# Value half of the up-projection weights from block 3 on: scaled and split to fp16 on ScalarE and VectorE, then turned by DMA transpose instead of TensorE

A Trainium2 kernel in raw Bass, reviewed for correctness before it was run.

## The reference

~~~python
import numpy as np
import jax
import jax.numpy as jnp
def _softmax(x, axis=-1):
    return jax.nn.softmax(x, axis=axis)
def _gelu(x):
    return jax.nn.gelu(x, approximate=True)
def _silu(x):
    return jax.nn.silu(x)
def _sigmoid(x):
    return jax.nn.sigmoid(x)
def _layernorm(x, axis=-1, eps=1e-05):
    m = jnp.mean(x, axis=axis, keepdims=True)
    v = jnp.var(x, axis=axis, keepdims=True)
    return (x - m) / jnp.sqrt(v + eps)
def _scatter_add(tgt, idx, src, axis=0):
    return tgt.at[idx].add(src)
def _segment_sum(src, seg, n):
    return jax.ops.segment_sum(src, seg, n)
kernel_name = 'mk_cond_seq_d2_seqx_r2_607cf9'
def setup_inputs(seed: int=0):
    np.random.seed(seed)
    _w = jnp.asarray
    def _rec_inputs():
        import jax
        import jax.numpy as jnp
        _rk = jax.random.key(seed)
        x = -0.0003929 + 0.9999 * jax.random.normal(jax.random.fold_in(_rk, 1), (4, 1024, 512), jnp.float32)
        _lenS = 1024 - jax.random.randint(jax.random.fold_in(_rk, 7), (4,), 0, max(1, 1024 // 4) + 1, jnp.int32)
        _lenS2 = 1024 - jax.random.randint(jax.random.fold_in(_rk, 8), (4,), 0, max(1, 1024 // 4) + 1, jnp.int32)
        cond_256 = -0.0209273 + 1.04763 * jax.random.normal(jax.random.fold_in(_rk, 11), (4, 128), jnp.float32)
        return (x, cond_256)
    x, cond_256 = _rec_inputs()
    def _L0_cond_setup():
        import jax, jax.numpy as jnp
        import numpy as np
        EPS = 1e-06
        def act_quant(x):
            scale = 127.0 / jnp.clip(jnp.max(jnp.abs(x), axis=-1, keepdims=True), 1e-05, None)
            return jnp.clip(jnp.round(x * scale), -128.0, 127.0) / scale
        def weight_quant(w):
            scale = 1.0 / jnp.clip(jnp.mean(jnp.abs(w)), 1e-05, None)
            return jnp.clip(jnp.round(w * scale), -1.0, 1.0) / scale
        key = jax.random.key(seed)
        k0, k1, k2, k3, k4 = jax.random.split(key, 5)
        B, S, D, FF, C = (4, 2048, 512, 2048, 128)
        return {'x': jax.random.normal(k0, (B, S, D), jnp.float32), 'cond': jax.random.normal(k1, (B, C), jnp.float32), 'norm_w': jax.random.normal(k2, (D, C), jnp.float32) * 0.02, 'up_w': jax.random.normal(k3, (2 * FF, D), jnp.float32) * 0.02, 'down_w': jax.random.normal(k4, (D, FF), jnp.float32) * 0.02}
    _L0_cond_all = _L0_cond_setup()
    _L0_cond_in = {k: v for k, v in _L0_cond_all.items() if k in ('norm_w', 'up_w', 'down_w')}
    del _L0_cond_all
    def _L1_cond_setup():
        import jax, jax.numpy as jnp
        import numpy as np
        DIM = 512
        BN = 128
        H = 128
        DELTA_SCALE = 0.1
        key = jax.random.key(seed)
        ks = jax.random.split(key, 10)
        B, L = (16, 1024)
        def init(k, shape, fan_in):
            bound = 1.0 / np.sqrt(fan_in)
            return jax.random.uniform(k, shape, jnp.float32, -bound, bound)
        return {'x': jax.random.normal(ks[0], (B, L, DIM), jnp.float32), 'h_lang': jax.random.normal(ks[1], (B, H), jnp.float32), 'Wd': init(ks[2], (BN, DIM), DIM), 'bd': init(ks[3], (BN,), DIM), 'Wu': init(ks[4], (DIM, BN), BN), 'bu': init(ks[5], (DIM,), BN), 'Wdd': init(ks[6], (BN * DIM, H), H), 'bdd': init(ks[7], (BN * DIM,), H), 'Wdu': init(ks[8], (DIM * BN, H), H), 'bdu': init(ks[9], (DIM * BN,), H)}
    _L1_cond_all = _L1_cond_setup()
    _L1_cond_in = {k: v for k, v in _L1_cond_all.items() if k in ('Wd', 'bd', 'Wu', 'bu', 'Wdd', 'bdd', 'Wdu', 'bdu')}
    del _L1_cond_all
    return {'x': x, 'cond_256': cond_256, 'L0_cond_norm_w': _L0_cond_in['norm_w'], 'L0_cond_up_w': _L0_cond_in['up_w'], 'L0_cond_down_w': _L0_cond_in['down_w'], 'L1_cond_Wd': _L1_cond_in['Wd'], 'L1_cond_bd': _L1_cond_in['bd'], 'L1_cond_Wu': _L1_cond_in['Wu'], 'L1_cond_bu': _L1_cond_in['bu'], 'L1_cond_Wdd': _L1_cond_in['Wdd'], 'L1_cond_bdd': _L1_cond_in['bdd'], 'L1_cond_Wdu': _L1_cond_in['Wdu'], 'L1_cond_bdu': _L1_cond_in['bdu']}
def reference(x, cond_256, L0_cond_norm_w, L0_cond_up_w, L0_cond_down_w, L1_cond_Wd, L1_cond_bd, L1_cond_Wu, L1_cond_bu, L1_cond_Wdd, L1_cond_bdd, L1_cond_Wdu, L1_cond_bdu):
    import jax
    import jax.numpy as jnp
    def _L0_cond_ref(x, cond, norm_w, up_w, down_w):
        import jax, jax.numpy as jnp
        import numpy as np
        EPS = 1e-06
        def act_quant(x):
            scale = 127.0 / jnp.clip(jnp.max(jnp.abs(x), axis=-1, keepdims=True), 1e-05, None)
            return jnp.clip(jnp.round(x * scale), -128.0, 127.0) / scale
        def weight_quant(w):
            scale = 1.0 / jnp.clip(jnp.mean(jnp.abs(w)), 1e-05, None)
            return jnp.clip(jnp.round(w * scale), -1.0, 1.0) / scale
        scale = cond @ norm_w.T + 1.0
        ms = jnp.mean(x * x, axis=-1, keepdims=True)
        h = x * (scale[:, None, :] * jax.lax.rsqrt(ms + EPS))
        u = h @ up_w.T
        val, gate = jnp.split(u, 2, axis=-1)
        h = val * jax.nn.gelu(gate, approximate=False)
        hq = h + jax.lax.stop_gradient(act_quant(h) - h)
        wq = down_w + jax.lax.stop_gradient(weight_quant(down_w) - down_w)
        y = hq @ wq.T
        return y + x
    def _L1_cond_ref(x, h_lang, Wd, bd, Wu, bu, Wdd, bdd, Wdu, bdu):
        import jax, jax.numpy as jnp
        import numpy as np
        DIM = 512
        BN = 128
        H = 128
        DELTA_SCALE = 0.1
        B, L, D = x.shape
        dWd = ((h_lang @ Wdd.T + bdd) * DELTA_SCALE).reshape(B, BN, D)
        dWu = ((h_lang @ Wdu.T + bdu) * DELTA_SCALE).reshape(B, D, BN)
        Wd_b = Wd + dWd
        Wu_b = Wu + dWu
        down = jax.nn.relu(jnp.einsum('bld,bnd->bln', x, Wd_b) + bd)
        up = jnp.einsum('bln,bdn->bld', down, Wu_b) + bu
        return x + up
    x = _L0_cond_ref(x, cond_256, L0_cond_norm_w, L0_cond_up_w, L0_cond_down_w)
    x = _L1_cond_ref(x, cond_256, L1_cond_Wd, L1_cond_bd, L1_cond_Wu, L1_cond_bu, L1_cond_Wdd, L1_cond_bdd, L1_cond_Wdu, L1_cond_bdu)
    return x
_drawn_inputs = setup_inputs
def setup_inputs(seed=0):
    import zlib
    import numpy as np
    out = dict(_drawn_inputs(seed))
    spreads = {}
    factors = {'L1_cond_bd': 5.009}
    for name, (base, spread) in spreads.items():
        noise = np.random.default_rng([zlib.crc32(name.encode()), seed]).standard_normal(out[name].shape)
        drawn = base * np.exp(spread * noise) if base else spread * noise
        out[name] = jnp.asarray(drawn.astype(out[name].dtype))
    for name, factor in factors.items():
        out[name] = (out[name] * factor).astype(out[name].dtype)
    return out
~~~

## The kernel before

This version passed the check below.

Parts that the change does not touch are left out, as marked.

~~~python
from contextlib import ExitStack
import concourse.bass as bass
from concourse import mybir
F32 = mybir.dt.float32
F32R = mybir.dt.float32r
F16 = mybir.dt.float16
BF16 = mybir.dt.bfloat16
F8 = mybir.dt.float8e4
I32 = mybir.dt.int32
ALU = mybir.AluOpType
ACT = mybir.ActivationFunctionType
AX = mybir.AxisListType
P = 128
ROUND = 1.5 * 2.0 ** 23
DELTA_SCALE = 0.1
EPS = 1e-6
X_BITS = 9
EXPONENT = 0x7F800000
ONE_EXPONENT = 2.0 ** 23
W_BITS = 14
def conditioned_block(nc, x, cond, norm_w, up_w, down_w, Wd, bd, Wu, bu, Wdd, bdd, Wdu, bdu, out):
    NB, L, D = x.shape
    C = cond.shape[1]
    FF = down_w.shape[1]
    BN = Wd.shape[0]
    N = NB * L
    CH = 512
    NCH = N // CH
    TT = CH // P
    KD = D // P
    FT = FF // P
    HB = C // 32
    GROUPS = 16
    UNITS, NAT, NATT = 128, 3, 5
# ... lines 35 to 37 left out
    x1_dram = nc.dram_tensor("x1_scratch", (N, D), F32, kind="Internal").ap()
    delta_dram = nc.dram_tensor("delta_scratch", (GROUPS, P, 512), F32, kind="Internal").ap()
# ... lines 40 to 42 left out
    with ExitStack() as ctx:
        def sb(name, shape, dt):
            return ctx.enter_context(nc.sbuf_tensor(name, shape, dt))
        def sem(name):
            return ctx.enter_context(nc.semaphore(name))
# ... lines 48 to 99 left out
        with (nc.sbuf_tensor("delta_reg", [P, NAT + NATT, 1024], F32) as delta_reg,
              nc.sbuf_tensor("w_hi", [P, KD, 2 * FF], F16) as w_hi,
              nc.sbuf_tensor("w_lo", [P, KD, 2 * FF], F16) as w_lo):
# ... lines 103 to 111 left out
        with nc.sbuf_tensor("x1T", [P, 2, KD, CH], F32) as x1T:
# ... lines 113 to 119 left out
        bank = [ctx.enter_context(nc.psum_tensor(f"bank{i}", [P, 512], F32)) for i in range(8)]
        GATE, VAL = [bank[0], bank[1]], [bank[2], bank[3]]
        Y, HY, TA, TB = bank[4:8]
        def upn(jj, i):
            o = (jj % 3) * 1024 + i * 512
            return qreg[:, o:o + 512]
        def piece(p):
            o = 3072 + (p % 2) * 512
            return qreg[:, o:o + 512]
        def piece_q(p):
            return xr[:, 0, :].bitcast(BF16)[:, (p % 2) * 512:(p % 2 + 1) * 512]
        def down_rows(dt):
            o = (4, 8, 12, 8)[dt]
            return h[:, o:o + 4, :].rearrange("p a b -> p (a b)")
        base = [s_bc[:, :], xr[:, 0, :], piece(0), piece(1)]
        def w_bank(jj):
            return (VAL[1], GATE[1]) if jj == 1 else (Y, TB)
        def x_bank(k):
            return (GATE[1], TA, VAL[0], HY)[k]
        x1_buf = [xn[:, :, :], x_split[:, 0, :].rearrange("p (t d) -> p t d", t=TT), h[:, 8:12, :], h[:, 12:16, :]]
        out_buf = [out_own[:, 0, :, :], out_own[:, 1, :, :], h[:, 0:4, :], h[:, 4:8, :]]
        RING = 4
        delta_d = delta_reg[:, 0:2, :].rearrange("p s e -> p (s e)").rearrange("p (b d) -> p b d", b=NB)
        delta_u = delta_reg[:, 2:4, :].rearrange("p s e -> p (s e)").rearrange("p (k b n) -> p k b n", k=KD, b=NB)
        x1_bank = [GATE[0], VAL[0], GATE[1], VAL[1]]
        up_bank = [HY, TB, Y, TA]
        x1_order = (1, 2, 3, 0)
        cond_rep = xr[0:NB, 0, :]
        ident_ready, consts_ready = sem("ident_ready"), sem("consts_ready")
        small_in, base_in, cond_in = sem("small_in"), sem("base_in"), sem("cond_in")
        setup_pe, setup_act, setup_dve = (sem(n) for n in ("setup_pe", "setup_act", "setup_dve"))
        max_turned, max_found, max_spread = sem("max_turned"), sem("max_found"), sem("max_spread")
        desc_done, cond_spread, cond_turned, cond_copied, cond_ready, sc_copied = (sem(n) for n in ("desc_done", "cond_spread", "cond_turned", "cond_copied", "cond_ready", "sc_copied"))
        nat_in = [sem(f"nat_in{t}") for t in range(NAT)]
        upn_in = [sem(f"upn_in{i}") for i in range(3)]
        w_squared, w_expd, w_scaled, w1_scaled, w_turned = sem("w_squared"), sem("w_expd"), sem("w_scaled"), sem("w1_scaled"), sem("w_turned")
        w_hi_done, w_lo_done = sem("w_hi_done"), sem("w_lo_done")
        rows_in = [sem(f"rows_in{i}") for i in range(4)]
        rows_summed = sem("rows_summed")
        piece_in = [sem(f"piece_in{i}") for i in range(2)]
        piece_biased, piece_quant, mean_step, base_done = (sem(n) for n in (
            "piece_biased", "piece_quant", "mean_step", "base_done"))
        x0_in = [sem(f"x0_in{t}") for t in range(TT)]
        x_in, x_squared, ms_done, x_rstd, x_scaled = sem("x_in"), sem("x_squared"), sem("ms_done"), sem("x_rstd"), sem("x_scaled")
        x2_squared, x2_scaled = sem("x2_squared"), sem("x2_scaled")
        ta_full, ta_freed, x_hi_done, x_lo_done, x_turned = (sem(n) for n in (
            "ta_full", "ta_freed", "x_hi_done", "x_lo_done", "x_turned"))
        gate_full, val_full, gelu_done, h_done, abs_done, max_done = (sem(n) for n in (
            "gate_full", "val_full", "gelu_done", "h_done", "abs_done", "max_done"))
        absrun_turned, max_read, scale_step, s_turned, s_bc_done = (sem(n) for n in (
            "absrun_turned", "max_read", "scale_step", "s_turned", "s_bc_done"))
        h_scaled, q_done = sem("h_scaled"), sem("q_done")
        nat_turned, delta_mm, stage_full, stage_free = (sem(n) for n in (
# ... lines 173 to 186 left out
        TA_BASE = KD
        TA_SC = TA_BASE + 2
        TA_MEAN = TA_SC + 1
        TA_PIECE = TA_MEAN + 1
# ... lines 191 to 230 left out
        def _(sp):
            def load_x(c):
                if c == 1:
                    sp.wait_ge(ta_full, KD)
                else:
                    sp.wait_ge(x_turned, 32 * TT * (c - 1))
                sp.dma_start(xn[:, :, :], rows(xt, c)).then_inc(x_in, 16)
            def turn_x(n, t):
                cols = slice(t * P, (t + 1) * P)
                sp.wait_ge(x_hi_done, KD + TT * (n - 1) + t + 1)
                sp.dma_start(xh[:, n % 2, :, cols], xn_hi[:, t, :], transpose=True).then_inc(x_turned, 16)
                sp.wait_ge(x_lo_done, TT * (n - 1) + t + 1)
                sp.dma_start(xl[:, n % 2, :, cols], xn_lo[:, t, :], transpose=True).then_inc(x_turned, 16)
            def load_up(jj):
                if jj >= 3:
                    sp.wait_ge(w_turned, 2 * (jj - 2))
                for i in range(2):
                    r = (jj + FT * i) * P
                    sp.dma_start(upn(jj, i), up_w[r:r + P, :]).then_inc(upn_in[jj % 3], 16)
            def load_rows(dt):
                if dt == 3:
                    sp.wait_ge(rows_summed, 4)
                sp.dma_start(down_rows(dt), down_w[dt * P:(dt + 1) * P, :]).then_inc(rows_in[dt], 16)
            def load_pieces(i):
                for p in (2 * i, 2 * i + 1):
                    if i == 0 and p == 0:
                        sp.wait_ge(ta_full, TA_BASE + 2)
                    if i > 0:
                        sp.wait_ge(piece_quant, 4 * (i - 1) + 3 + p % 2)
                    dt, fb = p // 4, p % 4
                    sp.dma_start(piece(p), down_w[dt * P:(dt + 1) * P, fb * 512:(fb + 1) * 512]).then_inc(piece_in[p % 2], 16)
            def load_nat(u):
                m, t = u // 4, u % 4
                src = (Wdd, Wdu)[m % 2].rearrange("(a u p e) h -> u p a (e h)", a=2, p=P, e=4)[4 * (m // 2) + t]
                if u >= NAT:
                    sp.wait_ge(nat_turned, u - NAT + 1)
                sp.dma_start(nat[:, u % NAT, :, :], src).then_inc(nat_in[u % NAT], 16)
            def store_stage(m):
                sp.wait_ge(stage_full, m // 2 + 2)
# ... lines 270 to 305 left out
            def run(c, par, b):
                first, last = is_first(c), b is None
                for j in range(FT):
# ... lines 309 to 311 left out
                        load_rows(2)
                    if not last and j == (0 if first else 1):
                        load_x(c + 1)
                    if not last:
                        for t in turns_in(c, j):
                            turn_x(c + 1, t)
                    if last and j == 4:
                        sp.wait_ge(x_turned, 32 * TT * c)
                        load_x1(0)
                        sp.wait_ge(val_full, FT * c)
                        load_x1(1)
                    if first and j == 4:
                        load_rows(3)
                    for i in pairs_in(c, j, -1):
                        load_pieces(i)
                    if first and j == 11:
                        for u in range(NAT):
                            load_nat(u)
                    for u in units_at(c, j):
                        if u + NAT < UNITS:
                            load_nat(u + NAT)
                    if not first:
                        if j in (7, 8):
                            load_xr(c - 1, j - 7)
                        if 10 <= j < 10 + TT:
                            store_x1(c - 1, j - 10)
                        if j in (11, 12):
                            load_xr(c - 1, j - 9)
                    for m in batch_at(c, j):
                        if m % 2 == 1:
                            store_stage(m)
# ... lines 343 to 426 left out
        def _(act):
# ... lines 428 to 434 left out
            def x_hi_first(k):
                if k == 0:
                    act.wait_ge(sc_copied, 1)
                act.wait_ge(ta_full, k + 1)
                act.activation(xh[:, 0, k, :], x_bank(k)[:, :], ACT.Copy, scale=sc_now[:, k:k + 1]).then_inc(x_hi_done, 1)
            def x_high(n, t):
                act.wait_ge(x_scaled, TT * n + t)
                if t == 0 and n > 1:
                    act.wait_ge(x_turned, 32 * TT * (n - 1))
                act.activation(xn_hi[:, t, :], xn[:, t, :], ACT.Copy).then_inc(x_hi_done, 1)
            def copy_row(b):
                act.wait_ge(ta_full, ta_row(b) + 1)
                if b > 0:
                    act.wait_ge(x_scaled, TT * 2 * b - 1)
                act.activation(sc_row[:, :], TA[:, :], ACT.Copy).then_inc(ta_freed, 1)
            def w_square(jj):
                act.wait_ge(upn_in[jj % 3], 32 * (jj // 3 + 1))
                for i in range(2):
                    m = 2 * jj + i
                    if m > 0:
                        act.wait_ge(w_squared, m)
                    act.activation(xr[:, 1, :], upn(jj, i), ACT.Square, accum_out=wss[:, m:m + 1]).then_inc(w_squared, 1)
            def w_hi_half(jj, halves=range(2)):
                for p in halves:
                    i = 1 - p
                    m, ft = 2 * jj + p, jj + FT * i
                    act.wait_ge(w_turned, m + 1)
                    act.activation(w_hi[:, :, ft * P:(ft + 1) * P],
                                   w_bank(jj)[i][:, :].rearrange("p (k f) -> p k f", k=KD), ACT.Copy).then_inc(w_hi_done, 1)
            def copy_pieces(i):
                dt, f0 = i // 2, 8 * (i % 2)
                act.wait_ge(ta_full, TA_PIECE + i + 1)
                act.activation(wqT[:, f0:f0 + 8, dt * P:(dt + 1) * P],
                               TA[:, :].bitcast(BF16).rearrange("p (f d) -> p f d", f=8), ACT.Copy, saturate=False).then_inc(ta_freed, 1)
            def round_pair(c, k0):
                for k in (k0, k0 + 1):
                    act.wait_ge(h_scaled, FT * c + k + 1)
                    act.activation(h[:, k, :], h[:, k, :], ACT.Copy, bias=ROUND).then_inc(round_added, 1)
                for k in (k0, k0 + 1):
                    act.wait_ge(round_added, FT * c + k + 1)
                    act.activation(q[:, k, :], h[:, k, :], ACT.Copy, bias=-ROUND).then_inc(q_done, 1)
            def copy_scales(c):
                act.wait_ge(s_turned, c + 1)
                act.activation(s_bc[:, :], TB[:, :], ACT.Copy).then_inc(s_bc_done, 1)
            def bias_pieces(i):
                for p in (2 * i, 2 * i + 1):
                    act.wait_ge(piece_in[p % 2], 16 * (p // 2 + 1))
                    if p == 0:
                        act.wait_ge(mean_step, 3)
                    act.activation(piece(p), piece(p), ACT.Copy, scale=wtot[:, 2:3], bias=ROUND).then_inc(piece_biased, 1)
            def read_sums(m):
                act.wait_ge(delta_mm, m + 2)
                act.wait_ge(stage_free, 16 * (m // 2 + 1))
                act.activation(stage[:, :], HY[:, :], ACT.Copy).then_inc(stage_full, 1)
            def run(c, par, b):
                first, last = is_first(c), b is None
                for j in range(FT):
# ... lines 492 to 497 left out
                    act.activation(g[:, j % 2, :], GATE[j % 2][:, :], ACT.Gelu,
                                   scale=desc[:, 2 * j + 1:2 * j + 2]).then_inc(gelu_done, 1)
                    if first and j == 0:
                        w_square(3)
# ... lines 502 to 536 left out
            act.wait_ge(setup_pe, 1)
            act.activation(g[:, 1, :], GATE[0][:, :], ACT.Copy).then_inc(setup_act, 1)
            for t in (0, 1, 3):
                square_x(0, 0, t)
            w_square(0)
            act.wait_ge(x_rstd, 2)
            act.activation(xn[:, 2, :], xn[:, 2, :], ACT.Copy, scale=rstd[:, 2:3]).then_inc(x2_scaled, 1)
            w_square(1)
            x_hi_first(0)
# ... lines 546 to 549 left out
            for i in (1, 0):
                act.wait_ge(w_expd, 6)
                act.activation(upn(1, i), upn(1, i), ACT.Copy, scale=winv[:, 2 + i:3 + i]).then_inc(w1_scaled, 1)
            w_square(2)
            w_hi_half(1)
            chunks(run)
            def copy_x1(c, par, slices=range(KD)):
                for k in slices:
                    act.wait_ge(x1_turned, KD * c + k + 1)
                    act.activation(x1T[:, par, k, :], x1_bank[k][:, :], ACT.Copy).then_inc(x1T_done, 1)
            def relu_down(c, bank):
                act.wait_ge(down_full, c + 1)
                act.activation(down_f32[:, c, :], bank[:, :], ACT.Relu, bias=bdc[:, 0:1]).then_inc(relu_done, 1)
            def copy_x1_high(c, par):
                if c > 2:
                    act.wait_ge(down_full, c - 1)
                for i, k in enumerate(x1_order):
                    act.wait_ge(x1_turned, KD * c + i + 1)
                    act.activation(x1_hi[:, par, k, :], x1_bank[k][:, :], ACT.Copy).then_inc(x1T_done, 1)
            def relu_halves(c, par):
                act.wait_ge(down_full, c + 1)
# ... lines 571 to 575 left out
                for cols in relu_pieces(c):
                    for half in (down_hi, down_f32):
                        act.activation(half[:, par, cols], x1_bank[0][:, cols], ACT.Relu, bias=bdc[:, 0:1]).then_inc(relu_done, 1)
            def round_tiles(m0, m1):
                for m in range(m0, m1):
                    k = 2 * m + 1
                    act.wait_ge(h_scaled, FT * (NCH - 1) + k + 1)
                    act.activation(h[:, k, :], h[:, k, :], ACT.Copy, bias=ROUND).then_inc(round_added, 1)
                    act.wait_ge(round_added, FT * (NCH - 1) + m + 1)
                    act.activation(q[:, k, :], h[:, k, :], ACT.Copy, bias=-ROUND).then_inc(q_done_act, 1)
            act.wait_ge(bd_in, 16)
            copy_x1(0, 0)
# ... lines 588 to 597 left out
                relu_halves(c, c % 2)
        @block.vector
        def _(dve):
            def w_exponents(jj):
                a, b = 2 * jj, 2 * jj + 2
                dve.wait_ge(w_squared, 2 * jj + 2)
                dve.tensor_scalar(wexp[:, a:b], wss[:, a:b].bitcast(I32), 24, 23,
                                  ALU.logical_shift_right, ALU.logical_shift_left).then_inc(w_expd, 1)
                dve.wait_ge(w_expd, 3 * jj + 1)
                dve.tensor_scalar(winv[:, a:b].bitcast(I32), wexp[:, a:b], -1.0, (190.0 + W_BITS) * ONE_EXPONENT,
                                  ALU.mult, ALU.add).then_inc(w_expd, 1)
                dve.tensor_scalar(desc[:, a:b].bitcast(I32), wexp[:, a:b], 1.0, (64.0 - W_BITS) * ONE_EXPONENT,
                                  ALU.mult, ALU.add).then_inc(w_expd, 1)
                dve.wait_ge(w_expd, 3 * jj + 3)
            def w_scale(jj, halves=range(2)):
                for i in (1 - p for p in halves):
                    m = 2 * jj + i
                    dve.tensor_scalar(upn(jj, i), upn(jj, i), winv[:, m:m + 1], None, ALU.mult).then_inc(w_scaled, 1)
            def scale_descales(a, b):
                dve.tensor_scalar(desc[:, a:b], desc[:, a:b], pow2[:, 0:1], 2.0 ** -X_BITS, ALU.mult, ALU.mult).then_inc(desc_done, 1)
            def w_lo_half(jj, halves=range(2)):
                for p in halves:
                    i = 1 - p
                    m, ft = 2 * jj + p, jj + FT * i
                    cols = slice(ft * P, (ft + 1) * P)
                    dve.wait_ge(w_hi_done, m + 1)
                    dve.tensor_tensor(w_lo[:, :, cols], w_bank(jj)[i][:, :].rearrange("p (k f) -> p k f", k=KD),
                                      w_hi[:, :, cols], ALU.subtract).then_inc(w_lo_done, 1)
            def mean_square(n):
                dve.wait_ge(x_squared, TT * (n + 1) - 1)
                dve.tensor_scalar(ss[:, :], ss[:, :], 1.0 / D, EPS, ALU.mult, ALU.add).then_inc(ms_done, 1)
            def x_lo_first(k):
                if k == 0:
                    dve.wait_ge(sc_copied, 1)
                dve.wait_ge(x_hi_done, k + 1)
                dve.scalar_tensor_tensor(xl[:, 0, k, :], x_bank(k)[:, :], sc_now[:, k:k + 1], xh[:, 0, k, :],
                                         ALU.mult, ALU.subtract).then_inc(ta_freed, 1)
            def scale_x(n, t, b):
                if t == 0:
                    dve.wait_ge(x_rstd, n + 2)
                    dve.wait_ge(ta_freed, ta_row(b) + 1)
                dve.scalar_tensor_tensor(xn[:, t, :], xn[:, t, :], rstd[:, t:t + 1], sc_row[:, :],
                                         ALU.mult, ALU.mult).then_inc(x_scaled, 1)
            def x_lower(n, t):
                dve.wait_ge(x_hi_done, KD + TT * (n - 1) + t + 1)
                dve.tensor_tensor(xn_lo[:, t, :], xn[:, t, :], xn_hi[:, t, :], ALU.subtract).then_inc(x_lo_done, 1)
            def finish_max(c):
                dve.wait_ge(absrun_turned, c + 1)
# ... lines 646 to 650 left out
                dve.wait_ge(scale_step, 4 * c + 2)
                dve.tensor_scalar(s4[:, :], rs[:, :], 127.0, None, ALU.mult).then_inc(scale_step, 1)
                dve.tensor_scalar(fy[:, :], mc[:, :], wtot[:, 3:4], None, ALU.mult).then_inc(scale_step, 1)
            def quantise(c, k0):
                if k0 == 0:
                    dve.wait_ge(s_bc_done, c + 1)
                for k in (k0, k0 + 1):
                    dve.tensor_tensor(h[:, k, :], h[:, k, :], s_bc[:, :], ALU.mult).then_inc(h_scaled, 1)
            def quant_pieces(i):
                for p in (2 * i, 2 * i + 1):
# ... lines 661 to 664 left out
                for p in (2 * i, 2 * i + 1):
                    dve.wait_ge(piece_quant, 4 * i + 1 + p % 2)
                    dve.tensor_scalar(piece_q(p), piece(p), ROUND, None, ALU.subtract).then_inc(piece_quant, 1)
            def turn_nat(u):
                t = u % NATT
                dve.wait_ge(nat_in[u % NAT], 16 * (u // NAT + 1))
                if u >= NATT:
                    dve.wait_ge(delta_mm, (u - NATT) // 4 + 2)
                for kk in range(2):
                    last = dve.transpose(natT[:, t, kk, :, :].rearrange("p a (r e) -> p e a r", e=4), nat[:, u % NAT, kk, :])
# ... lines 675 to 683 left out
            def layer_of_batch(b):
                if b == 0:
                    for i, (turned, base_w, w) in enumerate(((HY, base_wd, wd_first), (TB, base_wu, wu_first))):
                        dve.wait_ge(delta_turned, i + 1)
                        dve.scalar_tensor_tensor(w[:, :], turned[:, :], DELTA_SCALE, base_w[:, :],
                                                 ALU.mult, ALU.add).then_inc(layers_ready, 1)
                    return
                for i, (turned, base_w, hi, lo) in enumerate((
# ... lines 692 to 694 left out
                    if b + i > 1:
                        dve.wait_ge(layers_split, 2 * (b - 1) + i)
                    dve.scalar_tensor_tensor(s_bc[:, :], turned, DELTA_SCALE, base_w, ALU.mult, ALU.add).then_inc(layers_ready, 1)
                    dve.wait_ge(layers_ready, 2 * b + i + 1)
                    dve.tensor_copy(hi, s_bc[:, :]).then_inc(layers_hi, 1)
                    dve.wait_ge(layers_hi, 2 * (b - 1) + i + 1)
                    if i == 0:
                        dve.tensor_tensor(lo, s_bc[:, :], hi, ALU.subtract).then_inc(layers_split, 1)
                    else:
                        dve.tensor_tensor(lo, s_bc[:, :].rearrange("p (k n) -> p k n", k=KD),
                                          hi.rearrange("p (k n) -> p k n", k=KD), ALU.subtract).then_inc(layers_split, 1)
            def x1_lower(c, par):
                for i, k in enumerate(x1_order):
                    dve.wait_ge(x1T_done, KD * c + i + 1)
                    dve.tensor_tensor(x1_lo[:, par, k, :], x1_bank[k][:, :], x1_hi[:, par, k, :], ALU.subtract).then_inc(x1_split, 1)
            def down_lower(c, par):
                for i, cols in enumerate(relu_pieces(c)):
# ... lines 712 to 807 left out
            dve.wait_ge(x_squared, 2)
            dve.tensor_scalar(ss[:, 0:2], ss[:, 0:2], 1.0 / D, EPS, ALU.mult, ALU.add).then_inc(ms_done, 1)
            dve.wait_ge(setup_pe, 2)
            dve.tensor_scalar(sc[:, :, :], GATE[1][:, 0:KD * NB].rearrange("p (k b) -> p k b", k=KD), 1.0, None,
                              ALU.add).then_inc(setup_dve, 1)
            dve.wait_ge(setup_dve, 1)
            dve.scalar_tensor_tensor(sc_abs[:, :, :], sc[:, :, :], -1.0, sc[:, :, :], ALU.mult, ALU.max).then_inc(setup_dve, 1)
            dve.wait_ge(setup_dve, 2)
            dve.tensor_reduce(absmax[:, 0:1], sc_abs[:, :, :].rearrange("p k b -> p (k b)"), AX.X, ALU.max).then_inc(setup_dve, 1)
            dve.wait_ge(x_squared, 3)
            dve.wait_ge(x2_squared, 1)
            dve.tensor_scalar(ss[:, 2:4], ss[:, 2:4], 1.0 / D, EPS, ALU.mult, ALU.add).then_inc(ms_done, 1)
            dve.wait_ge(x_rstd, 1)
            for t in range(2):
                dve.tensor_scalar(xn[:, t, :], xn[:, t, :], rstd[:, t:t + 1], None, ALU.mult).then_inc(x_scaled, 1)
            dve.wait_ge(max_turned, 1)
            dve.tensor_reduce(max_row[:, :], VAL[1][0:1, 0:P], AX.X, ALU.max).then_inc(max_found, 1)
            dve.wait_ge(max_found, 1)
            dve.tensor_scalar(max_diag[:, :], identf[0:1, 0:1], max_row[:, 0:1], None, ALU.mult).then_inc(max_found, 1)
            dve.wait_ge(x_rstd, 2)
            dve.tensor_scalar(xn[:, 3, :], xn[:, 3, :], rstd[:, 3:4], None, ALU.mult).then_inc(x_scaled, 1)
            w_exponents(0)
            w_scale(0, (0,))
# ... lines 831 to 834 left out
            dve.wait_ge(setup_dve, 5)
            dve.tensor_scalar(inv2[:, :].bitcast(I32), pow2[:, :].bitcast(I32), -1.0, 254.0 * ONE_EXPONENT, ALU.mult, ALU.add).then_inc(setup_dve, 1)
            dve.wait_ge(setup_dve, 6)
            dve.tensor_scalar(sc_now[:, :], sc[:, :, 0], inv2[:, 0:1], 2.0 ** X_BITS, ALU.mult, ALU.mult).then_inc(sc_copied, 1)
            w_exponents(1)
            w_scale(0, (1,))
# ... lines 841 to 845 left out
            scale_descales(0, 4)
            dve.tensor_scalar(sc[:, :, :], sc[:, :, :], inv2[:, 0:1], 2.0 ** X_BITS, ALU.mult, ALU.mult).then_inc(setup_dve, 1)
            w_exponents(2)
            w_scale(2)
# ... lines 850 to 858 left out
            def quantise_last(k0):
                c = NCH - 1
                for k in (k0, k0 + 1):
                    dve.tensor_tensor(h[:, k, :], h[:, k, :], s_bc[:, :], ALU.mult).then_inc(h_scaled, 1)
                dve.wait_ge(h_scaled, FT * c + k0 + 1)
                dve.tensor_scalar(q[:, k0, :], h[:, k0, :], ROUND, ROUND, ALU.add, ALU.subtract).then_inc(q_done, 1)
            finish_max(NCH - 1)
            dve.wait_ge(s_bc_done, NCH)
            for k in range(0, FT, 2):
                quantise_last(k)
            for t in range(TT):
                residual(NCH - 1, t, x1_bank[t])
            add_up(0)
            x1_lower(2, 0)
            add_up(1)
            for c in range(2, NCH):
                down_lower(c, c % 2)
                if c + 1 < NCH:
                    x1_lower(c + 1, (c + 1) % 2)
                add_up(c)
        @block.tensor
        def _(pe):
            def turn_w(jj, halves=range(2)):
                for p in halves:
                    i, m = 1 - p, 2 * jj + p
                    if jj == 1:
                        pe.wait_ge(w1_scaled, p + 1)
                        pe.wait_ge(ta_freed, 1)
                        pe.wait_ge(setup_dve, 4)
                    else:
                        pe.wait_ge(w_scaled, m + 1 - 2 * (jj > 1))
                    if jj == 2:
                        pe.wait_ge(w_lo_done, p + 1)
                    if jj > 2:
                        pe.wait_ge(w_lo_done, m - 1)
                    for k in range(KD):
                        mm = pe.transpose(w_bank(jj)[i][:, k * P:(k + 1) * P], upn(jj, i)[:, k * P:(k + 1) * P], identf[:, :])
                    mm.then_inc(w_turned, 1)
            def spread_row(b):
                pe.wait_ge(ta_freed, ta_row(b))
                for k in range(KD):
                    mm = pe.transpose(TA[:, k * P:(k + 1) * P], sc[:, k, b:b + 1].to_broadcast([P, P]), identf[:, :])
                mm.then_inc(ta_full, 1)
            def turn_pieces(i):
                pe.wait_ge(piece_quant, 4 * i + 4)
                pe.wait_ge(ta_freed, TA_PIECE + i)
                for p in (2 * i, 2 * i + 1):
                    for a in range(4):
                        o = (4 * (p % 2) + a) * P
                        mm = pe.transpose(TA[:, :].bitcast(BF16)[:, o:o + P], piece_q(p)[:, a * P:(a + 1) * P], identb[:, :])
                mm.then_inc(ta_full, 1)
            def up_products(par, ft, bank, done):
                cols = slice(ft * P, (ft + 1) * P)
                for k in range(KD):
# ... lines 913 to 916 left out
            def first_products():
                gate, val = slice(FT * P, (FT + 1) * P), slice(0, P)
                def high_high(k, cols, bank):
                    pe.matmul(bank[:, :], w_hi[:, k, cols], xh[:, 0, k, :], start=(k == 0), stop=False)
                def high_low(k, cols, bank):
                    return pe.matmul(bank[:, :], w_hi[:, k, cols], xl[:, 0, k, :], start=False, stop=(k == KD - 1))
                def low_high(k, cols, bank):
                    pe.matmul(bank[:, :], w_lo[:, k, cols], xh[:, 0, k, :], start=False, stop=False)
                pe.wait_ge(w_hi_done, 1)
                pe.wait_ge(x_hi_done, 1)
                high_high(0, gate, GATE[0])
# ... lines 928 to 931 left out
                high_high(1, gate, GATE[0])
                pe.wait_ge(w_lo_done, 1)
                low_high(0, gate, GATE[0])
                low_high(1, gate, GATE[0])
# ... lines 936 to 946 left out
                mm.then_inc(gate_full, 1)
                pe.wait_ge(w_hi_done, 2)
                for k in range(KD):
                    high_high(k, val, VAL[0])
                turn_w(1)
                pe.wait_ge(w_lo_done, 2)
                for k in range(KD):
                    low_high(k, val, VAL[0])
# ... lines 955 to 1010 left out
                    for t in range(TT):
                        mm = pe.matmul(x1_bank[t][:, :], q[:, f, t * P:(t + 1) * P], wqT[:, f, :], start=(f == 0), stop=(f == FT - 1))
                        if f == FT - 1:
                            mm.then_inc(y_full, 1)
            def run(c, par, b):
                first, last = is_first(c), b is None
                if not first:
                    pe.wait_ge(x_turned, 32 * TT * c)
                    pe.wait_ge(h_done, FT * c - 1)
                for j in range(FT):
                    n = FT * c + j
                    if first and j == 0:
                        first_products()
                        continue
                    if first:
                        pe.wait_ge(w_lo_done, 2 * j + 1)
                    if not (first and j < 2):
                        pe.wait_ge(gelu_done, n - 1)
                    up_products(par, FT + j, GATE[j % 2], gate_full)
                    if not first and j == 0:
                        turn_absrun(c - 1)
                    for m in batch_at(c, j):
                        delta_products(m)
                    if last and 10 <= j < 14:
                        turn_deltas(j - 10)
                    if first and j in (2, 3):
                        if j == 2:
                            pe.wait_ge(base_done, 2)
                        pe.wait_ge(ta_freed, TA_BASE + j - 2)
                        for k in range(KD):
                            mm = pe.transpose(TA[:, k * P:(k + 1) * P], base[2 * (j - 2)][:, k * P:(k + 1) * P], identf[:, :])
                        mm.then_inc(ta_full, 1)
                    if first and j + 2 < FT:
                        turn_w(j + 2)
                    if not (first and j < 2):
                        pe.wait_ge(h_done, n - 1)
                    if first:
                        pe.wait_ge(w_lo_done, 2 * j + 2)
                    up_products(par, j, VAL[j % 2], val_full)
                    if first and j == 8:
                        pe.wait_ge(mean_step, 1)
                        pe.wait_ge(ta_freed, TA_MEAN)
                        pe.matmul(TA[:, 0:1], ones[:, :], wtot[:, 0:1], start=True, stop=True).then_inc(ta_full, 1)
                    if not first and j == 0:
                        spread_scales(c - 1)
                    if row_in(c, j):
                        spread_row(b)
                    for i in pairs_in(c, j, 1):
                        turn_pieces(i)
                    if not first and 9 <= j < 9 + TT:
                        down_products(c - 1, j - 9)
            def keep_busy(count, bank=Y):
                for _ in range(count):
# ... lines 1064 to 1085 left out
            pe.wait_ge(consts_ready, 3)
            pe.matmul(VAL[1][0:1, 0:P], absmax[:, :], identf[:, :], start=True, stop=True).then_inc(max_turned, 1)
            keep_busy(4)
            for t in range(2):
# ... lines 1090 to 1092 left out
            pe.wait_ge(max_found, 2)
            pe.matmul(VAL[1][:, P:P + 1], ones[0:1, :], max_diag[:, :], start=True, stop=True).then_inc(max_spread, 1)
            keep_busy(4)
            pe.wait_ge(x_scaled, 3)
# ... lines 1097 to 1124 left out
            def up_layer_first(c):
                pe.wait_ge(relu_done, 2)
                for t in range(TT):
                    if c == 1:
                        pe.wait_ge(up_done, t + 1)
                    pe.matmul(up_bank[t][:, :], down_f32[:, c, t * P:(t + 1) * P], wu_first[:, :],
                              start=True, stop=True).then_inc(up_full, 1)
            def turn_x1(c):
                pe.wait_ge(x1_in[c % RING], 16 * (c // RING + 1))
# ... lines 1134 to 1198 left out
INPUTS = ["x", "cond_256", "L0_cond_norm_w", "L0_cond_up_w", "L0_cond_down_w", "L1_cond_Wd", "L1_cond_bd", "L1_cond_Wu",
          "L1_cond_bu", "L1_cond_Wdd", "L1_cond_bdd", "L1_cond_Wdu", "L1_cond_bdu"]
def kernel(**inputs):
# ... lines 1202 to 1206 left out
    for name in INPUTS:
        a = np.ascontiguousarray(inputs[name])
        arrays[f"in_{name}"] = a
        args.append(nc.dram_tensor(f"in_{name}", a.shape, mybir.dt.from_np(a.dtype), kind="ExternalInput").ap())
    out = nc.dram_tensor("out_y", arrays["in_x"].shape, F32, kind="ExternalOutput").ap()
# ... lines 1212 to 1215 left out
~~~

## The change

In the first chunk, TensorE turns every 128-row block of `up_w` through PSUM, and ScalarE and VectorE then split it into `w_hi` and `w_lo`. From block `SPLIT = 3` on, the change takes the value half off TensorE. ScalarE writes its scaled fp16 high part and VectorE its low part into a double buffer, `w_parts`, laid in the last slot of `delta_reg`, and SP transposes both straight into `w_hi` and `w_lo`. The gate half keeps the old path, `halves_done` renumbers the shared counters, and `value_high`, `value_low` and `value_turned` order the new path.

~~~diff
--- before.py
+++ after.py
@@ -131,8 +131,12 @@
         def down_rows(dt):
             o = (4, 8, 12, 8)[dt]
             return h[:, o:o + 4, :].rearrange("p a b -> p (a b)")
         base = [s_bc[:, :], xr[:, 0, :], piece(0), piece(1)]
+        SPLIT = 3
+        w_parts = delta_reg[:, NAT + NATT - 1, :].bitcast(F16).rearrange("p (n v d) -> p n v d", n=2, v=2)
+        def halves_done(jj, p):
+            return 2 * jj + p + 1 if jj < SPLIT else SPLIT + jj + 1
         def w_bank(jj):
             return (VAL[1], GATE[1]) if jj == 1 else (Y, TB)
         def x_bank(k):
             return (GATE[1], TA, VAL[0], HY)[k]
@@ -153,8 +157,9 @@
         nat_in = [sem(f"nat_in{t}") for t in range(NAT)]
         upn_in = [sem(f"upn_in{i}") for i in range(3)]
         w_squared, w_expd, w_scaled, w1_scaled, w_turned = sem("w_squared"), sem("w_expd"), sem("w_scaled"), sem("w1_scaled"), sem("w_turned")
         w_hi_done, w_lo_done = sem("w_hi_done"), sem("w_lo_done")
+        value_high, value_low, value_turned = sem("value_high"), sem("value_low"), sem("value_turned")
         rows_in = [sem(f"rows_in{i}") for i in range(4)]
         rows_summed = sem("rows_summed")
         piece_in = [sem(f"piece_in{i}") for i in range(2)]
         piece_biased, piece_quant, mean_step, base_done = (sem(n) for n in (
@@ -242,12 +247,20 @@
                 sp.wait_ge(x_lo_done, TT * (n - 1) + t + 1)
                 sp.dma_start(xl[:, n % 2, :, cols], xn_lo[:, t, :], transpose=True).then_inc(x_turned, 16)
             def load_up(jj):
                 if jj >= 3:
-                    sp.wait_ge(w_turned, 2 * (jj - 2))
+                    sp.wait_ge(w_turned, halves_done(jj - 3, 1))
+                if jj >= 3 + SPLIT:
+                    sp.wait_ge(value_low, jj - 2 - SPLIT)
                 for i in range(2):
                     r = (jj + FT * i) * P
                     sp.dma_start(upn(jj, i), up_w[r:r + P, :]).then_inc(upn_in[jj % 3], 16)
+            def turn_value(jj):
+                cols = slice(jj * P, (jj + 1) * P)
+                sp.wait_ge(value_high, jj - SPLIT + 1)
+                sp.dma_start(w_hi[:, :, cols], w_parts[:, jj % 2, 0, :], transpose=True).then_inc(value_turned, 16)
+                sp.wait_ge(value_low, jj - SPLIT + 1)
+                sp.dma_start(w_lo[:, :, cols], w_parts[:, jj % 2, 1, :], transpose=True).then_inc(value_turned, 16)
             def load_rows(dt):
                 if dt == 3:
                     sp.wait_ge(rows_summed, 4)
                 sp.dma_start(down_rows(dt), down_w[dt * P:(dt + 1) * P, :]).then_inc(rows_in[dt], 16)
@@ -323,8 +336,10 @@
                     if first and j == 4:
                         load_rows(3)
                     for i in pairs_in(c, j, -1):
                         load_pieces(i)
+                    if first and SPLIT <= j + 2 < FT:
+                        turn_value(j + 2)
                     if first and j == 11:
                         for u in range(NAT):
                             load_nat(u)
                     for u in units_at(c, j):
@@ -454,12 +469,18 @@
                     if m > 0:
                         act.wait_ge(w_squared, m)
                     act.activation(xr[:, 1, :], upn(jj, i), ACT.Square, accum_out=wss[:, m:m + 1]).then_inc(w_squared, 1)
             def w_hi_half(jj, halves=range(2)):
+                if jj >= SPLIT:
+                    if jj >= SPLIT + 2:
+                        act.wait_ge(value_turned, 32 * (jj - 1 - SPLIT))
+                    act.wait_ge(w_expd, 3 * jj + 3)
+                    act.activation(w_parts[:, jj % 2, 0, :], upn(jj, 0), ACT.Copy, scale=winv[:, 2 * jj:2 * jj + 1]).then_inc(value_high, 1)
+                    halves = (0,)
                 for p in halves:
                     i = 1 - p
-                    m, ft = 2 * jj + p, jj + FT * i
-                    act.wait_ge(w_turned, m + 1)
+                    ft = jj + FT * i
+                    act.wait_ge(w_turned, halves_done(jj, p))
                     act.activation(w_hi[:, :, ft * P:(ft + 1) * P],
                                    w_bank(jj)[i][:, :].rearrange("p (k f) -> p k f", k=KD), ACT.Copy).then_inc(w_hi_done, 1)
             def copy_pieces(i):
                 dt, f0 = i // 2, 8 * (i % 2)
@@ -609,19 +630,24 @@
                 dve.tensor_scalar(desc[:, a:b].bitcast(I32), wexp[:, a:b], 1.0, (64.0 - W_BITS) * ONE_EXPONENT,
                                   ALU.mult, ALU.add).then_inc(w_expd, 1)
                 dve.wait_ge(w_expd, 3 * jj + 3)
             def w_scale(jj, halves=range(2)):
-                for i in (1 - p for p in halves):
+                for i in (1 - p for p in (halves if jj < SPLIT else (0,))):
                     m = 2 * jj + i
                     dve.tensor_scalar(upn(jj, i), upn(jj, i), winv[:, m:m + 1], None, ALU.mult).then_inc(w_scaled, 1)
             def scale_descales(a, b):
                 dve.tensor_scalar(desc[:, a:b], desc[:, a:b], pow2[:, 0:1], 2.0 ** -X_BITS, ALU.mult, ALU.mult).then_inc(desc_done, 1)
             def w_lo_half(jj, halves=range(2)):
+                if jj >= SPLIT:
+                    dve.wait_ge(value_high, jj - SPLIT + 1)
+                    dve.scalar_tensor_tensor(w_parts[:, jj % 2, 1, :], upn(jj, 0), winv[:, 2 * jj:2 * jj + 1], w_parts[:, jj % 2, 0, :],
+                                             ALU.mult, ALU.subtract).then_inc(value_low, 1)
+                    halves = (0,)
                 for p in halves:
                     i = 1 - p
-                    m, ft = 2 * jj + p, jj + FT * i
+                    ft = jj + FT * i
                     cols = slice(ft * P, (ft + 1) * P)
-                    dve.wait_ge(w_hi_done, m + 1)
+                    dve.wait_ge(w_hi_done, halves_done(jj, p))
                     dve.tensor_tensor(w_lo[:, :, cols], w_bank(jj)[i][:, :].rearrange("p (k f) -> p k f", k=KD),
                                       w_hi[:, :, cols], ALU.subtract).then_inc(w_lo_done, 1)
             def mean_square(n):
                 dve.wait_ge(x_squared, TT * (n + 1) - 1)
@@ -878,20 +904,20 @@
                 add_up(c)
         @block.tensor
         def _(pe):
             def turn_w(jj, halves=range(2)):
-                for p in halves:
-                    i, m = 1 - p, 2 * jj + p
+                for p in halves if jj < SPLIT else (0,):
+                    i = 1 - p
                     if jj == 1:
                         pe.wait_ge(w1_scaled, p + 1)
                         pe.wait_ge(ta_freed, 1)
                         pe.wait_ge(setup_dve, 4)
                     else:
-                        pe.wait_ge(w_scaled, m + 1 - 2 * (jj > 1))
+                        pe.wait_ge(w_scaled, halves_done(jj, p) - 2 * (jj > 1))
                     if jj == 2:
                         pe.wait_ge(w_lo_done, p + 1)
                     if jj > 2:
-                        pe.wait_ge(w_lo_done, m - 1)
+                        pe.wait_ge(w_lo_done, halves_done(jj - 1, p))
                     for k in range(KD):
                         mm = pe.transpose(w_bank(jj)[i][:, k * P:(k + 1) * P], upn(jj, i)[:, k * P:(k + 1) * P], identf[:, :])
                     mm.then_inc(w_turned, 1)
             def spread_row(b):
@@ -1022,9 +1048,9 @@
                     if first and j == 0:
                         first_products()
                         continue
                     if first:
-                        pe.wait_ge(w_lo_done, 2 * j + 1)
+                        pe.wait_ge(w_lo_done, halves_done(j, 0))
                     if not (first and j < 2):
                         pe.wait_ge(gelu_done, n - 1)
                     up_products(par, FT + j, GATE[j % 2], gate_full)
                     if not first and j == 0:
@@ -1044,9 +1070,12 @@
                         turn_w(j + 2)
                     if not (first and j < 2):
                         pe.wait_ge(h_done, n - 1)
                     if first:
-                        pe.wait_ge(w_lo_done, 2 * j + 2)
+                        if j < SPLIT:
+                            pe.wait_ge(w_lo_done, halves_done(j, 1))
+                        else:
+                            pe.wait_ge(value_turned, 32 * (j - SPLIT + 1))
                     up_products(par, j, VAL[j % 2], val_full)
                     if first and j == 8:
                         pe.wait_ge(mean_step, 1)
                         pe.wait_ge(ta_freed, TA_MEAN)
~~~

## The check

The check is the build for the chip, then a run in the instruction-level simulator with its race detector on. The run must end, and the outputs must be finite and agree with the reference within bounds. The ways it can end:

A. it passes
B. a data race: two accesses to the same memory (SBUF, PSUM or DRAM) that nothing orders, a PSUM bank conflict among them
C. a semaphore race: a wait that different increments can meet, or an increment or clear that is not ordered with a wait and can change what the wait sees
D. deadlock or hang: instructions wait on each other for ever, whether the build finds the cycle, the simulator stops, or the run times out
E. NaN or inf turns up in an output or on the way
F. wrong values: finite, but they differ from the reference by more than the check allows
G. a read of memory that was never written or still holds another tile's data, or an access out of bounds
H. the build refuses the kernel: no space, an operand or instruction that the hardware rules do not allow, or a check of the builder such as low-precision accumulation
I. the chip stops the program with an error

## The review, before the run

**Least trusted: `value_turned`.**
- Two SP transposes per block each add 16 to this one semaphore. Call them hi(jj) and lo(jj).
- Two places wait on partial counts. PE waits `value_turned, 32 * (j - SPLIT + 1)` before the value products. ScalarE waits `32 * (jj - 1 - SPLIT)` before it reuses a `w_parts` slot.
- A partial count names particular DMAs only if block jj has landed before block jj+1 is issued.

What gates the issue of hi(4)?
- SP waits only `value_high >= 2`, which is ScalarE's `w_hi_half(4)`.
- That call has no `value_turned` wait, because the guard is `jj >= SPLIT + 2`.
- lo(4) waits `value_low >= 2`, which follows from `value_high`.
- SP never waits on `value_turned` itself.
- The engine chains give no order either. The first consumer of hi(3) and lo(3) is PE's value product at j = 3. Block 4 is prepared about two steps ahead, since SP's step j calls `turn_value(j + 2)`.

So hi(3), lo(3), hi(4) and lo(4) can all be in flight together.
- - PE's `>= 32` at j = 3 can be met with part of hi(4)'s increments while lo(3) is still writing `w_lo`.
- ScalarE's `>= 32` before block 5 has the same ambiguity. It guards the overwrite of `w_parts[:, 1, 0, :]`.
- The pattern repeats at every later block. `w_hi_half(jj)` proves only blocks up to jj-2, so blocks jj-1 and jj always overlap on the counter.
- Sharing the SP queue is not an order. The Trainium skill's DMA page says completion is not FIFO per issuing engine and asks for one semaphore per in-flight slot.

Much of the rest of the kernel follows that rule.
- `upn_in`, `nat_in`, `piece_in` and `x1_in` are split by slot.
- `x_turned` is one semaphore, but its visible waits are for a whole chunk. `x_high` waits for the previous chunk's total before the next chunk's transposes can be issued.
- `value_turned` has neither protection. Indexing it by `jj % 2` would restore it.

**Second doubt: `w_parts` aliases `natT` slot 4** (`delta_reg` slot 7).
- `turn_nat(4)` writes that slot. The last `w_parts` reads are block 15's, issued at SP step 13 of chunk 0.
- If unit 4 comes after DVE's last product of chunk 0, `val_full` orders it, because PE has then waited `value_turned` 32·13 = 416.
- `units_at` is not shown. Natural loads start only at j = 11, so the slot is probably free in time.

**Checked and found consistent**
- `w_turned`, `w_hi_done` and `w_lo_done`: 6 after block 2, then one per block. `halves_done(3)` = 7 and `halves_done(15)` = 19.
- `w_scaled`: 4 after block 2 (block 1 uses `w1_scaled`), then one each. PE waits 7-2 = 5 up to 17.
- `upn` reuse: `load_up(6)` waits `w_turned` 7 and `value_low` 1. `value_low` follows `value_high`, so both readers of `upn(3, 0)` are done.
- DVE's write of the low slot waits for `value_high(jj)`, which follows ScalarE's slot wait. It is therefore only as sound as that wait.
- Bank TB: `turn_w(3)` waits `w_lo_done` 5, the last reader of block 2's gate half. Bank Y is not written by `turn_w` after block 2.
- `winv`: ScalarE waits `w_expd >= 3*jj + 3`. DVE ends `w_exponents` on the same count.
- Deadlock: value block jj needs transposes only through jj-2, which SP reaches two steps earlier. No cycle appears in the visible code.
- Shapes: 1024 fp32 become 2048 fp16, which is 2×2×512. The [128, 512] to [128, 4, 128] transpose matches `turn_x`; dtype is 2-byte and column offsets are multiples of 256 bytes.
- All visible transposes are on SP, so there is one transpose stream.
- Numerics: `winv` is a power of two, so scaling is exact. The hi/lo split gives the same values as before.

In the simulator the transposes may well land in order, leaving the values right. The failure is the missing order on the semaphore, which the race detector should report.

Chances: A 17%, B 12%, C 60%, D 5%, E 1%, F 2%, G 1%, H 2%, I 0%.

Forecast: C.

## The result

The version failed with a semaphore race.

~~~text
SemaphoreRace: PE (I-5215) waits for semaphore $132 value_turned >= 32, which can be met by SP (I-86) (incremented it to 16), SP (I-88) (incremented it to 32) and also by SP (I-94) (incremented it to 48), SP (I-96) (incremented it to 64): on hardware the wait may pass after either.
~~~

## The repair

A later version passed the same check. Against the failing version:

~~~diff
--- before.py
+++ after.py
@@ -152,19 +152,20 @@
         ident_ready, consts_ready = sem("ident_ready"), sem("consts_ready")
         small_in, base_in, cond_in = sem("small_in"), sem("base_in"), sem("cond_in")
         setup_pe, setup_act, setup_dve = (sem(n) for n in ("setup_pe", "setup_act", "setup_dve"))
         max_turned, max_found, max_spread = sem("max_turned"), sem("max_found"), sem("max_spread")
         desc_done, cond_spread, cond_turned, cond_copied, cond_ready, sc_copied = (sem(n) for n in ("desc_done", "cond_spread", "cond_turned", "cond_copied", "cond_ready", "sc_copied"))
         nat_in = [sem(f"nat_in{t}") for t in range(NAT)]
         upn_in = [sem(f"upn_in{i}") for i in range(3)]
         w_squared, w_expd, w_scaled, w1_scaled, w_turned = sem("w_squared"), sem("w_expd"), sem("w_scaled"), sem("w1_scaled"), sem("w_turned")
         w_hi_done, w_lo_done = sem("w_hi_done"), sem("w_lo_done")
-        value_high, value_low, value_turned = sem("value_high"), sem("value_low"), sem("value_turned")
+        value_high, value_low = sem("value_high"), sem("value_low")
+        value_turned = [sem(f"value_turned{i}") for i in range(2)]
         rows_in = [sem(f"rows_in{i}") for i in range(4)]
         rows_summed = sem("rows_summed")
         piece_in = [sem(f"piece_in{i}") for i in range(2)]
         piece_biased, piece_quant, mean_step, base_done = (sem(n) for n in (
             "piece_biased", "piece_quant", "mean_step", "base_done"))
         x0_in = [sem(f"x0_in{t}") for t in range(TT)]
         x_in, x_squared, ms_done, x_rstd, x_scaled = sem("x_in"), sem("x_squared"), sem("ms_done"), sem("x_rstd"), sem("x_scaled")
         x2_squared, x2_scaled = sem("x2_squared"), sem("x2_scaled")
         ta_full, ta_freed, x_hi_done, x_lo_done, x_turned = (sem(n) for n in (
@@ -251,21 +252,21 @@
                     sp.wait_ge(w_turned, halves_done(jj - 3, 1))
                 if jj >= 3 + SPLIT:
                     sp.wait_ge(value_low, jj - 2 - SPLIT)
                 for i in range(2):
                     r = (jj + FT * i) * P
                     sp.dma_start(upn(jj, i), up_w[r:r + P, :]).then_inc(upn_in[jj % 3], 16)
             def turn_value(jj):
                 cols = slice(jj * P, (jj + 1) * P)
                 sp.wait_ge(value_high, jj - SPLIT + 1)
-                sp.dma_start(w_hi[:, :, cols], w_parts[:, jj % 2, 0, :], transpose=True).then_inc(value_turned, 16)
+                sp.dma_start(w_hi[:, :, cols], w_parts[:, jj % 2, 0, :], transpose=True).then_inc(value_turned[jj % 2], 16)
                 sp.wait_ge(value_low, jj - SPLIT + 1)
-                sp.dma_start(w_lo[:, :, cols], w_parts[:, jj % 2, 1, :], transpose=True).then_inc(value_turned, 16)
+                sp.dma_start(w_lo[:, :, cols], w_parts[:, jj % 2, 1, :], transpose=True).then_inc(value_turned[jj % 2], 16)
             def load_rows(dt):
                 if dt == 3:
                     sp.wait_ge(rows_summed, 4)
                 sp.dma_start(down_rows(dt), down_w[dt * P:(dt + 1) * P, :]).then_inc(rows_in[dt], 16)
             def load_pieces(i):
                 for p in (2 * i, 2 * i + 1):
                     if i == 0 and p == 0:
                         sp.wait_ge(ta_full, TA_BASE + 2)
                     if i > 0:
@@ -466,19 +467,19 @@
                 act.wait_ge(upn_in[jj % 3], 32 * (jj // 3 + 1))
                 for i in range(2):
                     m = 2 * jj + i
                     if m > 0:
                         act.wait_ge(w_squared, m)
                     act.activation(xr[:, 1, :], upn(jj, i), ACT.Square, accum_out=wss[:, m:m + 1]).then_inc(w_squared, 1)
             def w_hi_half(jj, halves=range(2)):
                 if jj >= SPLIT:
                     if jj >= SPLIT + 2:
-                        act.wait_ge(value_turned, 32 * (jj - 1 - SPLIT))
+                        act.wait_ge(value_turned[jj % 2], 32 * ((jj - SPLIT) // 2))
                     act.wait_ge(w_expd, 3 * jj + 3)
                     act.activation(w_parts[:, jj % 2, 0, :], upn(jj, 0), ACT.Copy, scale=winv[:, 2 * jj:2 * jj + 1]).then_inc(value_high, 1)
                     halves = (0,)
                 for p in halves:
                     i = 1 - p
                     ft = jj + FT * i
                     act.wait_ge(w_turned, halves_done(jj, p))
                     act.activation(w_hi[:, :, ft * P:(ft + 1) * P],
                                    w_bank(jj)[i][:, :].rearrange("p (k f) -> p k f", k=KD), ACT.Copy).then_inc(w_hi_done, 1)
@@ -1068,19 +1069,19 @@
                         mm.then_inc(ta_full, 1)
                     if first and j + 2 < FT:
                         turn_w(j + 2)
                     if not (first and j < 2):
                         pe.wait_ge(h_done, n - 1)
                     if first:
                         if j < SPLIT:
                             pe.wait_ge(w_lo_done, halves_done(j, 1))
                         else:
-                            pe.wait_ge(value_turned, 32 * (j - SPLIT + 1))
+                            pe.wait_ge(value_turned[j % 2], 32 * ((j - SPLIT) // 2 + 1))
                     up_products(par, j, VAL[j % 2], val_full)
                     if first and j == 8:
                         pe.wait_ge(mean_step, 1)
                         pe.wait_ge(ta_freed, TA_MEAN)
                         pe.matmul(TA[:, 0:1], ones[:, :], wtot[:, 0:1], start=True, stop=True).then_inc(ta_full, 1)
                     if not first and j == 0:
                         spread_scales(c - 1)
                     if row_in(c, j):
                         spread_row(b)
~~~

## Why

**Lines at fault.** `turn_value` issues two transposes per block, and both end in `.then_inc(value_turned, 16)` on one semaphore. Two waits then treat a partial count as a statement about particular transposes:
- PE: `pe.wait_ge(value_turned, 32 * (j - SPLIT + 1))`, before the value products.
- ScalarE: `act.wait_ge(value_turned, 32 * (jj - 1 - SPLIT))`, before it reuses a `w_parts` slot.

**Tying the message to trips.** Only `turn_value` increments the semaphore. In the first chunk SP calls it once per step from j = 1, with `turn_value(3)`, to j = 13. Counting increments in order:
- I-86 (to 16) is the high transpose of block 3, and I-88 (to 32) is its low one.
- I-94 (to 48) and I-96 (to 64) are the high and low transposes of block 4.
- The PE wait for 32 is the j = 3 trip, since 32 · (3 − 3 + 1) = 32.

**Why block 4 can be in flight beside block 3.** SP issues block 4's transposes behind `value_high` ≥ 2 and `value_low` ≥ 2.
- ScalarE raises `value_high` for block 4 without any look at `value_turned`, because its guard is `if jj >= SPLIT + 2`.
- VectorE raises `value_low` behind `value_high`.
- Block 4 uses the other `w_parts` slot (`jj % 2`), so it has no need to wait for block 3's slot.

Nothing therefore requires I-86 and I-88 to finish before I-94 and I-96 are issued. Any two of the four supply 32. PE could pass with block 4's transposes already finished on some DMA engines while block 3's are still writing `w_hi` or `w_lo` on others.

The ScalarE wait before block 5 also asks for 32, with the same four transposes possible. The tool names only the PE wait. Whether the ScalarE wait would have been reported by itself is not shown.

**What the repair does.** `value_turned` becomes two semaphores chosen by `jj % 2`, the same index as the `w_parts` slot. The lines that matter are the new list, the two `then_inc(value_turned[jj % 2], 16)` lines and the two waits with thresholds recounted per parity.
- `value_turned[1]` carries blocks 3, 5, 7 and on; `value_turned[0]` carries blocks 4, 6, 8 and on.
- For block 5, ScalarE waits `value_turned[1]` ≥ 32 · ((5 − 3) // 2) = 32. At that time only block 3's two transposes have been able to raise it.
- Block 5's transposes wait on `value_high`, which follows that ScalarE wait. They cannot be issued until both of block 3's have landed.
- PE's waits are 32 at j = 3 and j = 4, and 64 at j = 5 and j = 6. Each is the full total of what can have been issued on that semaphore, or is already ordered below anything later.

This is a cure and does not merely silence the check. The order was already wanted by the slot reuse; the counter now has the same granularity as the slot. A block's two transposes still share a semaphore, which is sound because every wait asks for both. The changed `value_high, value_low` line only drops the old name.

**Not part of the fault.** The repair leaves alone `halves_done`, the aliasing of `w_parts` onto `delta_reg`, the thresholds on `w_turned`, `w_scaled`, `w_hi_done` and `w_lo_done`, and the fp16 split. The repaired version passed with them as they are.

**Not settled.** The run does not show whether the failing version would have given right values.

## On a chip

Harm is possible on a chip: PE could multiply with `w_hi` or `w_lo` columns of block 3 that have not landed, or ScalarE could overwrite a `w_parts` slot that a transpose is still reading, giving wrong numbers with no error. This rests on the code and on the Trainium skill's page "DMA: Bandwidth & Descriptors", which says completion is not FIFO per issuing engine and reports stale data on trn2 when two DMAs in flight shared one semaphore. How often it would happen here is not run.

## The review in hindsight

The review was right in place, mechanism and letter. The deciding step was to ask "What gates the issue of hi(4)?" and to answer it from the guard `jj >= SPLIT + 2`, instead of stopping at the fact that 32 equals one block's two increments. From there "hi(3), lo(3), hi(4) and lo(4) can all be in flight together" is the tool's list of four SP instructions, and "PE's `>= 32` at j = 3" is the wait it names.

It also compared the new semaphore with the kernel's slot-split ones and with `x_turned`, and saw which protection was missing. Its proposed remedy, indexing by `jj % 2`, is the repair that passed.

One sentence is loose: "`w_hi_half(jj)` proves only blocks up to jj-2" counts on a ScalarE wait that the bullet before it had just called ambiguous. This does not change the conclusion.

## What to carry to other kernels

When DMAs into a double buffer signal one semaphore, list for each wait every increment that could be issued before the transfers it is meant for have landed, theirs included. If that total exceeds the threshold, the wait does not say which transfer landed, even when all are issued from one queue. Give each buffer slot its own semaphore, recount the thresholds per slot, and check that the next use of a slot is issued only behind a wait for that slot's full count.
